# A change to a kernel

A Trainium2 kernel in raw Bass. Each change is traced through the code before it is run; then its result is given, and at the end why.

## The inputs

From the reference program:

~~~python
kernel_name = 'mk_recurrent_d1_jaxref_r8_88a42d'
~~~

The reference program's inputs, by name, type and shape:

~~~text
L0_attn_hidden_states: float32 [8, 512, 256]
L0_attn_Wq: float32 [256, 32, 64]
L0_attn_bq: float32 [32, 64]
L0_attn_Wk: float32 [256, 8, 64]
L0_attn_bk: float32 [8, 64]
L0_attn_Wv: float32 [256, 8, 64]
L0_attn_bv: float32 [8, 64]
L0_attn_Wo: float32 [32, 64, 256]
L0_attn_bo: float32 [256]
L0_attn_sinks: float32 [32]
L0_ffn_weight: float32 [256, 256]
L0_ffn_weight_scale: float32 []
L0_ffn_bias: float32 [256]
~~~

## The kernel

This version passes the check below. Parts that the changes do not touch are left out, as marked.

~~~python
from contextlib import ExitStack
import numpy as np
import concourse.bass as bass
import concourse.mybir as mybir
F32 = mybir.dt.float32
F32R = mybir.dt.float32r
BF16 = mybir.dt.bfloat16
U32 = mybir.dt.uint32
ALU = mybir.AluOpType
ACT = mybir.ActivationFunctionType
AX = mybir.AxisListType
P = 128
BATCH, SEQ, M = 8, 512, 256
HEADS, KV, D = 32, 8, 64
GROUP = HEADS // KV
TILES = SEQ // P
KT = M // P
HALF = D // 2
QUAD = P // HALF
QUADS = KV // QUAD
STEPS = BATCH * KV
NR = GROUP
DV = D + 1
V_SLOTS = KV + 1
W_K, W_V, W_Q = 0, QUADS * 2 * P, QUADS * 2 * P + KV * D
W_ALL = W_Q + KV * 2 * P
WINDOW = 128
WAVELENGTH = 150000.0
SCALE = D ** -0.25
LN_EPS = 1e-5
FP8_MAX, SCALE_EPS = 448.0, 1e-7
MASKED = -1e30
LOWEST = -3e38
EXPONENT_BITS = 0x7F800000
FP8_MIN_NORMAL = 2.0 ** -6
ROUND_TO_4_BITS = 1.5 * 2.0 ** 20
NP = 6
SIGMOID_LOWEST = -87.0
CHUNK = 1536
W_CHUNKS, O_CHUNKS = 2 * KT, 4
N_CHUNKS = W_CHUNKS + O_CHUNKS + 1
FIRST_CHUNKS = KT
Q_IN = 16 * 2
K_IN = 16 * 6
BLOCKS = [[k for k in (t - 1, t + 1, t) if 0 <= k < TILES] for t in range(TILES)]
FIRST = [sum(len(b) for b in BLOCKS[:t]) for t in range(TILES + 1)]
CUT = [sum(len(b) - 1 for b in BLOCKS[:t]) for t in range(TILES + 1)]
NB, NCUT = FIRST[-1], CUT[-1]
def upto(eng, sem, count):
    if count > 0:
        eng.wait_ge(sem, count)
def stand_apart(eng, passed):
    eng.sem_inc(passed, 1)
def back(step, q, n):
    return (step, q - n) if q >= n else (step - 1, q - n + TILES)
def real(step):
    return 0 <= step < STEPS
def window(q):
    k0 = max(q - 1, 0)
    return k0, (min(q + 1, TILES - 1) - k0 + 1) * P
def heads_of(q):
    return (0, 1, 2, 3) if q == TILES - 1 else (0, 2, 1, 3)
def chunk_at(n, k, q):
    if (k, q) in ((1, 2), (1, 3)):
        return ("k", 2 * n + 1, q - 2) if 0 <= n < BATCH else None
    if (k, q) in ((5, 3), (6, 1)):
        return ("k", 2 * n + 2, k - 5) if 0 <= n and n + 1 < BATCH else None
    if k == KV - 1 and q >= 1:
        return ("v", n + 1, q - 1) if n + 1 < BATCH else None
    if (k, q) == (0, 1):
        return ("v", n, TILES - 1) if 0 <= n < BATCH else None
    if (k, q) == (0, 2):
        return ("xq", n, 1) if 0 <= n < BATCH else None
    if (k, q) == (5, 2):
        return ("x", n + 1, 1) if n + 1 < BATCH else None
    return None
def gated_window_attention(nc, x, w_all, b_q, b_k, b_v, w_o, b_o, sinks, w_ffn, w_scale, b_ffn, rope_cos, rope_sin,
                           out):
    x_t = x.rearrange("b (t p) m -> b p t m", p=P)
    out_t = out.rearrange("b (t p) m -> b p t m", p=P)
    with ExitStack() as ctx:
        def sb(name, shape, dt):
            return ctx.enter_context(nc.sbuf_tensor(name, shape, dt))
# ... lines 84 to 137 left out
        junk = sb("junk", [P, 2, 3 * P], BF16)
        row_max = sb("row_max", [P, 2, 2, GROUP], F32)
        sink_exp = sb("sink_exp", [P, 2, TILES, GROUP], F32)
        stage = sb("stage", [P, 2 * CHUNK], F32)
        prob = stage[:, 0:NP * GROUP * P].rearrange("p (s n) -> p s n", s=NP)
        den = sb("den", [P, GROUP], F32)
        rden = sb("rden", [P, GROUP], F32)
        o_norm = sb("o_norm", [P, GROUP, D], F32)
        oT_hi = sb("oT_hi", [P, 2, KT * P], F32R)
        oT_lo = sb("oT_lo", [P, 2, KT * P], F32R)
        def bank(name):
            return ctx.enter_context(nc.psum_tensor(name, [P, 512], F32))
        ring = [bank(f"ring{i}") for i in range(3)]
# ... lines 151 to 153 left out
        pv = pv_bank[:, 0:GROUP * DV].rearrange("p (h d) -> p h d", h=GROUP)
        def sem(name):
            return ctx.enter_context(nc.semaphore(name))
# ... lines 157 to 161 left out
        s_w_lo_done = sem("w_lo_done")
# ... lines 163 to 218 left out
        s_max_pe = sem("max_pe")
        s_max_done = sem("max_done")
# ... lines 221 to 226 left out
        s_norm_self = sem("norm_self")
        s_norm_done = sem("norm_done")
        s_oT_pe = sem("oT_pe")
# ... lines 230 to 234 left out
        stage_in = [ctx.enter_context(nc.semaphore(f"stage_in{j}")) for j in range(2)]
# ... lines 236 to 247 left out
        FFN_CHUNK = W_CHUNKS
        def staged(n):
            width = chunks[n][1].shape[-1]
            return stage[:, (n % 2) * CHUNK:(n % 2) * CHUNK + width]
        def first_x(m):
            if m == 0:
                return x_in, s_x_got, 16
            return (gate, s_x_odd_got, 16 * (m // 2 + 1)) if m % 2 else (x_res, s_x_even_got, 16 * (m // 2))
        @block.sync
        def _(sp):
            def load_x(m):
                if m >= 3:
                    sp.wait_ge(s_ln_done, m - 1)
                buf, got, _ = first_x(m)
                sp.dma_start(buf[:, :, :], x_t[m]).then_inc(got, 16)
            def load_chunk(n):
                if n >= 2:
                    sp.wait_ge(s_w_lo_done, n - 1)
                sp.dma_start(staged(n), chunks[n][0]).then_inc(stage_in[n % 2], 16)
# ... lines 267 to 285 left out
            def highs_in(b):
                sp.wait_ge(s_qT_first_in, Q_IN * (b + 1))
                sp.wait_ge(s_qT_second_in, Q_IN * (b + 1))
                upto(sp, s_qT_high_in, 16 * b)
                sp.dma_start(qT_high[0:D, b % 2, :, :].bitcast(F32), qT_full[D:2 * D, b % 2, :, :].bitcast(F32)) \
                    .then_inc(s_qT_high_in, 16)
            def result(n, j):
                sp.wait_ge(s_fin_done, n * 2 + j + 1)
                sp.dma_start(out_t[n][:, 2 * j:2 * j + 2, :], x_res[:, 2 * j:2 * j + 2, :]).then_inc(s_out_put, 16)
# ... lines 295 to 342 left out
        def _(pool):
# ... lines 344 to 356 left out
            def rstd_of(i):
                pool.wait_ge(s_ln_stat, i + 1)
                nc.gpsimd.tensor_tensor(var_eps[:, :], moments[:, :, 1], eps[:, :], ALU.add).then_inc(s_ln_eps, 1)
                pool.wait_ge(s_ln_eps, i + 1)
                nc.gpsimd.tensor_tensor(rstd[:, :], var_eps[:, :], minus_half[:, :], ALU.pow).then_inc(s_ln_rstd, 1)
            def turn_even(a):
                pool.wait_ge(s_even_done, a + 1)
                upto(pool, s_qT_first_in, Q_IN * a)
                upto(pool, s_qT_second_in, Q_IN * a)
                nc.gpsimd.tensor_tensor(q_first[:, :], q_even[:, :], cos[:, :], ALU.mult).then_inc(s_rope, 1)
                nc.gpsimd.tensor_tensor(q_second[:, :], q_even[:, :], sin[:, :], ALU.mult).then_inc(s_rope, 1)
            def turn_odd(a):
                pool.wait_ge(s_odd_done, a + 1)
                nc.gpsimd.tensor_tensor(q_second_hi[:, :], q_odd[:, :], sin[:, :], ALU.mult).then_inc(s_rope, 1)
                pool.wait_ge(s_rope, 6 * a + 3)
                nc.gpsimd.tensor_tensor(q_first[:, :], q_first[:, :], q_second_hi[:, :], ALU.subtract) \
                    .then_inc(s_rope, 1)
            def turn_rest(a):
                nc.gpsimd.tensor_tensor(q_odd[:, :], q_odd[:, :], cos[:, :], ALU.mult).then_inc(s_rope, 1)
                pool.wait_ge(s_rope, 6 * a + 5)
                nc.gpsimd.tensor_tensor(q_second[:, :], q_second[:, :], q_odd[:, :], ALU.add).then_inc(s_rope, 1)
            def first_low(a):
                pool.wait_ge(s_first_hi, a + 1)
                nc.gpsimd.tensor_tensor(q_first[:, :], q_first[:, :], q_first_hi[:, :], ALU.subtract) \
                    .then_inc(s_first_lo, 1)
            def second_low(a):
                pool.wait_ge(s_second_hi, a + 1)
                nc.gpsimd.tensor_tensor(q_second[:, :], q_second[:, :], q_second_hi[:, :], ALU.subtract) \
                    .then_inc(s_second_lo, 1)
            def keys_sum(quad):
                pool.wait_ge(s_k_turned, 4 * quad + 4)
                nc.gpsimd.tensor_tensor(k_first[:, :], k_first[:, :], k_first_hi[:, :], ALU.subtract) \
                    .then_inc(s_k_summed, 1)
                nc.gpsimd.tensor_tensor(k_second[:, :], k_second[:, :], k_second_hi[:, :], ALU.add) \
                    .then_inc(s_k_summed, 1)
            def keys_low(quad):
                pool.wait_ge(s_k_hi, 2 * quad + 2)
                nc.gpsimd.tensor_tensor(k_first[:, :], k_first[:, :], k_first_hi[:, :], ALU.subtract) \
                    .then_inc(s_k_lo, 1)
                nc.gpsimd.tensor_tensor(k_second[:, :], k_second[:, :], k_second_hi[:, :], ALU.subtract) \
                    .then_inc(s_k_lo, 1)
            def finish(n, j):
                pool.wait_ge(s_gated, n * 2 + j + 1)
                pool.wait_ge(s_res_got, 16 * n + 16)
                nc.gpsimd.tensor_tensor(x_res[:, 2 * j:2 * j + 2, :], x_res[:, 2 * j:2 * j + 2, :],
                                        gate[:, 2 * j:2 * j + 2, :], ALU.add).then_inc(s_fin_done, 1)
            def cut(c, q):
                for n, k in enumerate(BLOCKS[q]):
                    if k == q:
                        continue
                    pool.wait_ge(s_exp_done, NB * c + FIRST[q] + n + 1)
                    sign = 1 if k > q else -1
                    pr = prob[:, q % 2 * 3 + n, :].rearrange("p (h n) -> p h n", h=GROUP)
                    stand_apart(pool, s_pool_passed)
                    nc.gpsimd.affine_select(out=pr, in_=pr, compare_op=ALU.is_ge, fill=0.0, base=0,
                                            pattern=[[0, GROUP], [sign, P]], channel_multiplier=-sign) \
                        .then_inc(s_cut_done, 1)
            def step(it):
# ... lines 415 to 417 left out
                new_keys = k in (2, 6) and quad < BATCH * QUADS
                for q in range(TILES):
                    if it < 0 and (it + 2) * TILES + q + 2 < BATCH:
                        rstd_of((it + 2) * TILES + q + 2)
                    if (k, q) == (1, 2) and 0 <= n < BATCH - 1:
                        rstd_of(n + BATCH)
                    if (k, q) == (6, 3) and new_keys:
                        keys_low(quad)
                    if real(it):
                        cut(it, q)
                    if q == 1 and real(a):
                        turn_even(a)
                        turn_odd(a)
                    if q == 2 and real(a):
                        turn_rest(a)
                        first_low(a)
                    if (k, q) in ((2, 0), (6, 2)) and new_keys:
                        keys_sum(quad)
                    if (k, q) == (2, 0) and new_keys:
                        keys_low(quad)
                    if q == 3 and real(a):
                        second_low(a)
                    if k == 0 and n >= 1 and q in (1, 3):
                        finish(n - 1, q // 2)
            rstd_of(0)
            rstd_of(1)
            for it in range(-2, STEPS + 1):
                step(it)
        @block.scalar
        def _(act):
            def chunk_high(n):
                act.wait_ge(stage_in[n % 2], 16 * (n // 2 + 1))
                if n == FFN_CHUNK:
                    act.wait_ge(s_const_in, 16 * len(consts))
                    nc.scalar.activation(staged(n), staged(n), ACT.Copy, scale=scale_w[:, 0:1]).then_inc(s_w_scaled, 1)
                    act.wait_ge(s_w_scaled, 1)
                nc.scalar.activation(chunks[n][1], staged(n), ACT.Copy).then_inc(s_w_hi_done, 1)
            act.wait_ge(s_id_ready, 3)
            nc.scalar.activation(ident_b[:, :], ident[:, :], ACT.Copy).then_inc(s_id_ready, 1)
            nc.scalar.activation(ident_r[:, :], ident[:, :], ACT.Copy).then_inc(s_id_ready, 1)
            def x_high(m, k):
                act.wait_ge(s_xT_pe, m * KT + k + 1)
                nc.scalar.activation(xT_hi[:, k, :], ring[2 - k][:, :], ACT.Copy).then_inc(s_xT_hi_done, 1)
            def xq_turned(m, k):
                act.wait_ge(s_xqT_pe, m * KT + k + 1)
                nc.scalar.activation(xqT[:, k, :], ring[2 - k][:, :], ACT.Copy).then_inc(s_xqT_done, 1)
            def scale_x(m):
                act.wait_ge(s_inv_ready, 1)
                act.wait_ge(s_xn_done, m + BATCH if m else 1)
                act.wait_ge(s_xT_pe, m * KT + KT)
                nc.scalar.activation(x_in[:, :, :], x_in[:, :, :], ACT.Copy, scale=inv_scale[:, 0:1]) \
                    .then_inc(s_x_scaled, 1)
            def ffn_exp(n, j):
                act.wait_ge(s_ffn_clamped, n * 2 + j + 1)
                nc.scalar.activation(ffn_e[:, :, :], ffn_e[:, :, :], ACT.Exp, scale=-1.0) \
                    .then_inc(s_ffn_exp, 1)
            def exps(c, q, n):
                act.wait_ge(s_score_pe, NB * c + FIRST[q] + n + 1)
                nc.scalar.activation(prob[:, q % 2 * 3 + n, :], score[(FIRST[q] + n) % 2][:, :], ACT.Exp) \
                    .then_inc(s_exp_done, 1)
            def even_out(a):
                act.wait_ge(s_q_pe, 2 * a + 1)
                upto(act, s_rope, 6 * (a - 1) + 2)
                nc.scalar.activation(q_even[:, :], ring[1][:, :], ACT.Identity,
                                     bias=q_bias[:, a % KV * 2:a % KV * 2 + 1]).then_inc(s_even_done, 1)
            def odd_out(a):
                act.wait_ge(s_q_pe, 2 * a + 2)
                upto(act, s_rope, 6 * a)
                nc.scalar.activation(q_odd[:, :], ring[1][:, :], ACT.Identity,
                                     bias=q_bias[:, a % KV * 2 + 1:a % KV * 2 + 2]).then_inc(s_odd_done, 1)
            def first_high(a):
                act.wait_ge(s_rope, 6 * a + 4)
                nc.scalar.activation(q_first_hi[:, :].bitcast(F32R), q_first[:, :], ACT.Copy).then_inc(s_first_hi, 1)
            def second_high(a):
                act.wait_ge(s_rope, 6 * a + 6)
                nc.scalar.activation(q_second_hi[:, :].bitcast(F32R), q_second[:, :], ACT.Copy) \
                    .then_inc(s_second_hi, 1)
            def keys_high(quad):
                act.wait_ge(s_k_summed, 2 * quad + 2)
                nc.scalar.activation(k_first_hi[:, :].bitcast(F32R), k_first[:, :], ACT.Copy).then_inc(s_k_hi, 1)
                nc.scalar.activation(k_second_hi[:, :].bitcast(F32R), k_second[:, :], ACT.Copy).then_inc(s_k_hi, 1)
            def max_rows(s, pair):
                act.wait_ge(s_max_turned_pe, 2 * s + pair + 1)
                for h in range(GROUP):
                    last = nc.scalar.activation(qT_high[D:D + NR, s % 2, h, pair * 2 * P:(pair + 1) * 2 * P],
                                                ring[2][0:NR, 0:2 * P], ACT.Copy, scale=ident[0:NR, h:h + 1])
                last.then_inc(s_max_rows_done, 1)
                act.wait_ge(s_neg_done, 2 * s + pair + 1)
                for h in range(GROUP):
                    col = s % KV * GROUP + h
                    last = nc.scalar.activation(sink_exp[:, s % 2, 2 * pair:2 * pair + 2, h],
                                                neg_parts[:, pair, :, h].bitcast(F32), ACT.Exp,
                                                bias=sink[:, col:col + 1])
                last.then_inc(s_sink_done, 1)
            def negated(s, pair):
                act.wait_ge(s_max_done, TILES * GROUP * s + 2 * GROUP * (pair + 1))
                upto(act, s_max_turned_pe, 2 * s + pair - 1)
                nc.scalar.activation(neg_parts[:, pair, :, :], row_max[:, pair, :, :], ACT.Copy, scale=-1.0) \
                    .then_inc(s_neg_done, 1)
            def o_high(c, q):
                act.wait_ge(s_oT_pe, TILES * c + q + 1)
                nc.scalar.activation(oT_hi[:, q % 2, :], ring[2][:, 0:KT * P], ACT.Copy).then_inc(s_oT_hi_done, 1)
            def step(it):
                n, k = it // KV, it % KV
                a, b = it + 2, it + 1
                quad = 2 * n + 1 + k // 4
                for q in range(TILES):
                    fill = (it + 2) * TILES + q
                    other = chunk_at(n, k, q)
                    if it == 0 and q == 0:
                        scale_x(0)
                        act.wait_ge(s_w_lo_done, N_CHUNKS)
                    if q == 0 and real(a):
                        even_out(a)
# ... lines 532 to 560 left out
                    if (k, q) == (6, 0) and 1 <= n + 1 < BATCH:
                        scale_x(n + 1)
                    if q == 0 and real(it):
                        negated(it, 1)
                    if q == 2 and real(b):
                        negated(b, 0)
            chunk_high(0)
            chunk_high(1)
            for k in range(KT):
                x_high(0, k)
            for it in range(-2, STEPS + 1):
                step(it)
        @block.vector
        def _(dve):
            def statistics(buf, tiles):
                for t in tiles:
                    nc.vector.bn_stats(stats[:, t, :], buf[:, t, :]).then_inc(s_ln_bn, 1)
# ... lines 578 to 591 left out
            def measure(m):
                dve.wait_ge(s_xn_done, m + 1)
                buf, _, _ = first_x(m)
                nc.vector.tensor_reduce(absmax[:, m:m + 1], buf[:, :, :], AX.XY, ALU.max,
                                        apply_absolute_value=True).then_inc(s_ln_done, 1)
            def chunk_low(n):
                dve.wait_ge(s_w_hi_done, n + 1)
                _, hi, lo = chunks[n]
                nc.vector.tensor_tensor(lo, staged(n), hi.bitcast(F32), ALU.subtract).then_inc(s_w_lo_done, 1)
# ... lines 601 to 617 left out
            def x_low(m, k):
                dve.wait_ge(s_xT_hi_done, KT * m + k + 1)
                nc.vector.tensor_tensor(xT_lo[:, k, :], ring[2 - k][:, :], xT_hi[:, k, :].bitcast(F32),
                                        ALU.subtract).then_inc(s_xT_lo_done, 1)
# ... lines 622 to 628 left out
            def ffn_clamp(n, j):
                dve.wait_ge(s_ffn_z, n * 2 + 2)
                dve.wait_ge(s_xq_done, n * 2 + 2)
                upto(dve, s_gate_done, n * 2 + j)
                nc.vector.tensor_scalar(ffn_e[:, :, :], gate[:, 2 * j:2 * j + 2, :], SIGMOID_LOWEST, None,
                                        ALU.max).then_inc(s_ffn_clamped, 1)
            def ffn_one_more(n, j):
                dve.wait_ge(s_ffn_exp, n * 2 + j + 1)
                nc.vector.tensor_scalar(ffn_e[:, :, :], ffn_e[:, :, :], 1.0, None, ALU.add).then_inc(s_ffn_sum, 1)
            def ffn_invert(n, j, part):
                if part == 0:
                    dve.wait_ge(s_ffn_sum, n * 2 + j + 1)
                e = ffn_e[:, part // 2, part % 2 * P:(part % 2 + 1) * P]
                nc.vector.reciprocal(e, e).then_inc(s_ffn_inverse, 1)
            def ffn_gate(n, j):
                dve.wait_ge(s_ffn_inverse, n * 8 + j * 4 + 4)
                pair = gate[:, 2 * j:2 * j + 2, :]
                nc.vector.tensor_tensor(pair, pair, ffn_e[:, :, :], ALU.mult).then_inc(s_gate_done, 1)
# ... lines 647 to 657 left out
            def keys_turn(quad, odd):
                dve.wait_ge(s_k_pe, 2 * quad + odd + 1)
                b = k_bias[:, quad % QUADS * 2 + odd:quad % QUADS * 2 + odd + 1]
                if odd:
                    parts = ((k_first_hi, sin), (k_second_hi, cos))
                else:
                    upto(dve, s_kT_in, K_IN * QUAD * quad)
                    parts = ((k_first, cos), (k_second, sin))
                for dst, turn in parts:
                    nc.vector.scalar_tensor_tensor(dst[:, :], ring[1][:, :], b, turn[:, :], ALU.add, ALU.mult) \
                        .then_inc(s_k_turned, 1)
            def values(m, t):
                dve.wait_ge(s_v_pe, TILES * m + t + 1)
                last = KV - 1 + m % 2
                nc.vector.tensor_tensor(v[:, 0:KV - 1, t, 0:D],
                                        ring[1][:, 0:(KV - 1) * D].rearrange("p (g d) -> p g d", d=D),
                                        v_bias[:, 0:(KV - 1) * D].rearrange("p (g d) -> p g d", d=D), ALU.add)
                nc.vector.tensor_tensor(v[:, last, t, 0:D], ring[1][:, (KV - 1) * D:], v_bias[:, (KV - 1) * D:],
                                        ALU.add).then_inc(s_v_done, 1)
            def maximum(b, q, h):
                dve.wait_ge(s_max_pe, TILES * GROUP * b + GROUP * q + heads_of(q).index(h) + 1)
                if q % 2 == 0 and h == 0:
                    upto(dve, s_neg_done, 2 * b + q // 2 - 2 + 1)
                k0, cols = window(q)
                m0 = (k0 - q + 1) * P
                stand_apart(dve, s_dve_passed)
                col = b % KV * GROUP + h
                nc.vector.tensor_tensor_reduce(junk[:, h % 2, 0:cols], ring[h % 2][:, 0:cols], mask[:, m0:m0 + cols],
                                               1.0, sink[:, col:col + 1], ALU.add, ALU.max,
                                               row_max[:, q // 2, q % 2, h:h + 1]).then_inc(s_max_done, 1)
            def normalised(c, q):
                i = TILES * c + q
                dve.wait_ge(s_sink_done, 2 * c + q // 2 + 1)
                dve.wait_ge(s_pv_pe, i + 1)
                nc.vector.tensor_tensor(den[:, :], pv[:, :, D], sink_exp[:, c % 2, q, :], ALU.add) \
                    .then_inc(s_norm_self, 1)
                dve.wait_ge(s_norm_self, 2 * i + 1)
                nc.vector.reciprocal(rden[:, :], den[:, :]).then_inc(s_norm_self, 1)
                dve.wait_ge(s_norm_self, 2 * i + 2)
                upto(dve, s_oT_pe, i)
                nc.vector.tensor_tensor(o_norm[:, :, :], pv[:, :, 0:D],
                                        rden[:, :].rearrange("p (h a) -> p h a", a=1).broadcast_to([P, GROUP, D]),
                                        ALU.mult).then_inc(s_norm_done, 1)
            def o_low(c, q):
                dve.wait_ge(s_oT_hi_done, TILES * c + q + 1)
                nc.vector.tensor_tensor(oT_lo[:, q % 2, :], ring[2][:, 0:KT * P], oT_hi[:, q % 2, :].bitcast(F32),
                                        ALU.subtract).then_inc(s_oT_lo_done, 1)
            def largest():
                dve.wait_ge(s_ln_done, BATCH)
                nc.vector.tensor_reduce(amax[:, :], absmax[:, :], AX.X, ALU.max).then_inc(s_amax_done, 1)
                dve.wait_ge(s_amax_pe, 1)
                nc.vector.tensor_reduce(scale_row[:, 0:1], ring[2][0:1, 0:P], AX.X, ALU.max).then_inc(s_amax_self, 1)
                dve.wait_ge(s_amax_self, 1)
                nc.vector.tensor_scalar(scale_row[:, 1:2], scale_row[:, 0:1], 1.0 / FP8_MAX, SCALE_EPS, ALU.mult,
                                        ALU.max).then_inc(s_amax_self, 1)
                dve.wait_ge(s_amax_self, 2)
                nc.vector.reciprocal(scale_row[:, 2:3], scale_row[:, 1:2]).then_inc(s_amax_self, 1)
                dve.wait_ge(s_scale_pe, 1)
                nc.vector.tensor_copy(inv_scale[:, :], ring[2][:, 0:1]).then_inc(s_inv_ready, 1)
            def beside(it, n, k, q):
                m = n + 1
                fill = (it + 2) * TILES + q
                if it < 0:
                    if fill + 2 < BATCH:
                        buf, got, count = first_x(fill + 2)
                        dve.wait_ge(got, count)
                        statistics(buf, range(TILES))
                        moments_of(fill + 2)
                    if 3 <= fill + 2 <= BATCH:
                        measure(fill + 1)
                    if fill == BATCH - 1:
                        largest()
                    return
                if (k, q) in ((0, 0), (0, 1)) and n == 0:
                    exponents(0, q)
                    quantise(0, q)
                if (k, q) in ((0, 1), (0, 3)) and n >= 1:
                    gated(n - 1, q // 2)
                if (k, q) in ((1, 0), (1, 1)) and m < BATCH:
                    if q == 0:
                        dve.wait_ge(s_x_got, 16 * (m + 1))
                    statistics(x_in, (2 * q, 2 * q + 1))
                    if q == 1:
                        moments_of(n + BATCH)
                if (k, q) in ((2, 1), (4, 1)) and m < BATCH:
                    normalise(n + BATCH, x_in, (k - 2, k - 1))
                if (k, q) in ((1, 0), (1, 2)) and n < BATCH:
                    ffn_bias_on(n, q // 2)
                if 2 <= k <= 5 and n < BATCH:
                    j, slot = k // 2 - 1, k % 2 * TILES + q
                    if slot == 0:
                        ffn_clamp(n, j)
                    elif slot == 2:
                        ffn_one_more(n, j)
                    elif 3 <= slot <= 6:
                        ffn_invert(n, j, slot - 3)
                    elif slot == 7:
                        ffn_gate(n, j)
                if k >= 6 and m < BATCH:
                    if (k, q) in ((6, 2), (7, 0)):
                        exponents(m, k - 6)
                    elif (k, q) in ((6, 3), (7, 1)):
                        quantise(m, k - 6)
            def step(it):
                n, k = it // KV, it % KV
                b = it + 1
                for q in range(TILES):
                    fill = (it + 2) * TILES + q
                    other = chunk_at(n, k, q)
                    r, tile = back(it + 1, q, 1)
                    if real(r):
                        maximum(r, tile, 0)
                    if other is not None:
                        if other[0] == "k":
                            keys_turn(other[1], other[2])
                        elif other[0] == "v":
                            values(other[1], other[2])
                        elif other[0] == "x":
                            x_low(other[1], 0)
                            x_low(other[1], 1)
                    beside(it, n, k, q)
                    for h in heads_of(tile)[1:]:
                        if real(r):
                            maximum(r, tile, h)
                    if real(back(it, q, 2)[0]):
                        o_low(*back(it, q, 2))
                    if real(back(it, q, 1)[0]):
                        normalised(*back(it, q, 1))
                    if it < 0 and fill + 2 < BATCH:
                        normalise(fill + 2, first_x(fill + 2)[0], range(TILES))
                    if it < 0 and fill + FIRST_CHUNKS < N_CHUNKS:
                        chunk_low(fill + FIRST_CHUNKS)
            nc.vector.memset(kT_low[D:D + 32, :, :].bitcast(F32), 1.0).then_inc(s_ones_ready, 1)
# ... lines 791 to 798 left out
            chunk_low(1)
            dve.wait_ge(s_const_in, 16 * len(consts))
            dve.wait_ge(s_x_odd_got, 16)
            statistics(gate, range(TILES))
# ... lines 803 to 810 left out
        def _(pe):
            def turn_x(m, k):
                for t in range(TILES):
                    last = nc.tensor.transpose(ring[2 - k][:, t * P:(t + 1) * P], x_in[:, t, k * P:(k + 1) * P],
                                               ident[:, :])
                last.then_inc(s_xT_pe, 1)
            def turn_xq(m, k):
                for t in range(TILES):
                    last = nc.tensor.matmul(ring[2 - k][:, t * P:(t + 1) * P], xq[:, t, k * P:(k + 1) * P],
                                            ident_b[:, :], start=True, stop=True)
                last.then_inc(s_xqT_pe, 1)
            def ffn(n, j):
                pe.wait_ge(s_xqT_done, n * KT + KT)
                for t in range(2):
                    tile = 2 * j + t
                    for k in range(KT):
                        for part in (ffn_hi, ffn_lo):
                            last = nc.tensor.matmul(ring[2][:, t * M:(t + 1) * M], xqT[:, k, tile * P:(tile + 1) * P],
                                                    part[:, k * M:(k + 1) * M], start=(k == 0 and part is ffn_hi),
                                                    stop=(k == KT - 1 and part is ffn_lo))
                last.then_inc(s_ffn_pe, 1)
            def project(col, done):
                products = [(w, xs, k) for k in range(KT)
                            for w, xs in ((w_hi, xT_hi), (w_lo, xT_hi), (w_hi, xT_lo))]
                for n, (w, xs, k) in enumerate(products):
                    last = nc.tensor.matmul(ring[1][:, :], w[:, k, col:col + P], xs[:, k, :], start=(n == 0),
                                            stop=(n == len(products) - 1))
                last.then_inc(done, 1)
            def project_values(t):
                products = [(xs, w, k) for k in range(KT)
                            for xs, w in ((xT_hi, w_hi), (xT_hi, w_lo), (xT_lo, w_hi))]
                for n, (xs, w, k) in enumerate(products):
                    last = nc.tensor.matmul(ring[1][:, :], xs[:, k, t * P:(t + 1) * P], w[:, k, W_V:W_V + KV * D],
                                            start=(n == 0), stop=(n == len(products) - 1))
                last.then_inc(s_v_pe, 1)
            def queries(a, odd):
                if odd:
                    pe.wait_ge(s_even_done, a + 1)
                else:
                    upto(pe, s_max_done, TILES * GROUP * (a - 1) - GROUP)
                    if a == KV * 0:
                        pe.wait_ge(s_k_turned, 4)
                    if a == 1:
                        pe.wait_ge(s_odd_done, 1)
                    if a == 2:
                        pe.wait_ge(s_w_lo_done, N_CHUNKS)
                project(W_Q + (a % KV * 2 + odd) * P, s_q_pe)
            def turn_max(s, pair):
                pe.wait_ge(s_neg_done, 2 * s + pair + 1)
                upto(pe, s_max_rows_done, 2 * s + pair)
                for t in range(2):
                    last = nc.tensor.matmul(ring[2][0:NR, t * P:(t + 1) * P], neg_parts[:, pair, t, :], ident_r[:, :],
                                            start=True, stop=True)
                last.then_inc(s_max_turned_pe, 1)
            def score_rows(b, q, h, it, slot):
                if q == 0 and h == 0:
                    pe.wait_ge(s_qT_first_in, Q_IN * (b + 1))
                    pe.wait_ge(s_qT_second_in, Q_IN * (b + 1))
                    pe.wait_ge(s_kT_in, K_IN * (b + 1))
                if h == 1:
                    other = chunk_at(it // KV, it % KV, slot)
                    if slot == 0 and real(it + 2):
                        pe.wait_ge(s_odd_done, it + 3)
                    elif other is not None:
                        ring1_read(other)
                done = TILES * GROUP * b + GROUP * q
                if h < 2:
                    upto(pe, s_max_done, done - (0 if h == 1 else 1 if q == 0 else 2))
                else:
                    pe.wait_ge(s_max_done, done + heads_of(q).index(h - 2) + 1)
                k0, cols = window(q)
                nc.tensor.matmul(ring[h % 2][:, 0:cols], qT_full[:, b % 2, h, q * P:(q + 1) * P],
                                 kT_high[:, b % 3, k0 * P:k0 * P + cols], start=True, stop=True).then_inc(s_max_pe, 1)
            def ring1_read(other):
                kind, i, j = other
                if kind == "k":
                    pe.wait_ge(s_k_turned, 4 * i + 2 * j + 2)
                elif kind == "v":
                    pe.wait_ge(s_v_done, TILES * i + j + 1)
                elif kind == "x":
                    pe.wait_ge(s_xT_lo_done, KT * i + KT)
                else:
                    pe.wait_ge(s_xqT_done, KT * i + KT)
            def scores(c, q, n):
                k, blk = BLOCKS[q][n], FIRST[q] + n
                if n == 0 and q == 0:
                    pe.wait_ge(s_qT_high_in, 16 * (c + 1))
                if n == 0 and q % 2 == 0:
                    pe.wait_ge(s_max_rows_done, 2 * c + q // 2 + 1)
                upto(pe, s_exp_done, NB * c + blk - 1)
                nc.tensor.matmul(score[blk % 2][:, :], kT_high[:, c % 3, k * P:(k + 1) * P],
                                 qT_full[:, c % 2, :, q * P:(q + 1) * P], start=True, stop=False)
                nc.tensor.matmul(score[blk % 2][:, :], kT_low[0:D + NR, c % 3, k * P:(k + 1) * P],
                                 qT_high[0:D + NR, c % 2, :, q * P:(q + 1) * P], start=False, stop=True) \
                    .then_inc(s_score_pe, 1)
            def weigh(c, q, h):
                if h == 0:
                    if c % KV == 0:
                        pe.wait_ge(s_v_done, TILES * (c // KV) + min(q + 2, TILES))
                    pe.wait_ge(s_exp_done, NB * c + FIRST[q + 1])
                    pe.wait_ge(s_cut_done, NCUT * c + CUT[q + 1])
                    upto(pe, s_norm_done, TILES * c + q)
                slot = c % KV if c % KV < KV - 1 else KV - 1 + c // KV % 2
                for n, k in enumerate(BLOCKS[q]):
                    last = nc.tensor.matmul(pv[:, h, :], prob[:, q % 2 * 3 + n, h * P:(h + 1) * P],
                                            v[:, slot, k, :], start=(n == 0), stop=(n == len(BLOCKS[q]) - 1))
                if h == GROUP - 1:
                    last.then_inc(s_pv_pe, 1)
            def turn_o(c, q):
                pe.wait_ge(s_norm_done, TILES * c + q + 1)
                upto(pe, s_oT_lo_done, TILES * c + q)
                o_flat = o_norm[:, :, :].rearrange("p h d -> p (h d)")
                for k in range(KT):
                    last = nc.tensor.transpose(ring[2][:, k * P:(k + 1) * P], o_flat[:, k * P:(k + 1) * P],
                                               ident[:, :])
                last.then_inc(s_oT_pe, 1)
            def out_project(c, q):
                fresh = c % KV == 0 and q % 2 == 0
                if fresh:
                    upto(pe, s_fin_read, (c // KV - 1) * 2 + q // 2 + 1)
                pe.wait_ge(s_oT_lo_done, TILES * c + q + 1)
                for k in range(KT):
                    for left, right in ((oT_hi, wo_hi), (oT_hi, wo_lo), (oT_lo, wo_hi)):
                        col = (c % KV * KT + k) * M
                        last = nc.tensor.matmul(acc[q // 2][:, (q % 2) * M:(q % 2 + 1) * M],
                                                left[:, q % 2, k * P:(k + 1) * P], right[:, col:col + M],
                                                start=fresh and k == 0 and left is oT_hi and right is wo_hi, stop=True,
                                                skip_group_check=True)
                last.then_inc(s_wo_pe, 1)
            def largest():
                pe.wait_ge(s_amax_done, 1)
                pe.wait_ge(s_max_rows_done, 1)
                nc.tensor.transpose(ring[2][0:1, 0:P], amax[:, :], ident[:, :]).then_inc(s_amax_pe, 1)
                pe.wait_ge(s_amax_self, 3)
                nc.tensor.matmul(ring[2][:, 0:1], ones[:, :], scale_row[:, 2:3], start=True, stop=True) \
                    .then_inc(s_scale_pe, 1)
# ... lines 947 to 961 left out
            def step(it):
                n, k = it // KV, it % KV
                b = it + 1
                for q in range(TILES):
# ... lines 966 to 968 left out
                    def ring2_free():
                        if real(c3[0]):
                            pe.wait_ge(s_oT_lo_done, TILES * c3[0] + c3[1] + 1)
                        elif it == 0 and q == 2:
                            pe.wait_ge(s_max_rows_done, 2)
                    def row(h):
                        if real(r):
                            score_rows(r, tile, h, it, q)
                    def weighed(h):
                        if real(c1[0]):
                            weigh(*c1, h)
                    def maxima_turn():
                        if q == 1 and real(it):
                            ring2_free()
                            if it == 0:
                                pe.wait_ge(s_inv_ready, 1)
                            turn_max(it, 1)
                        if q == 3 and real(b):
                            ring2_free()
                            turn_max(b, 0)
                    def heads_turn():
                        if real(c2[0]):
                            if q == 1 and real(it):
                                pe.wait_ge(s_max_rows_done, 2 * it + 2)
                            if q == 3 and real(b):
                                pe.wait_ge(s_max_rows_done, 2 * b + 1)
                            if other is not None and other[0] == "x":
                                pe.wait_ge(s_xT_lo_done, KT * other[1] + 1)
                            if other is not None and other[0] == "xq":
                                pe.wait_ge(s_xqT_done, KT * n + 1)
                            if (k, q) in ((1, 0), (1, 2)) and n < BATCH:
                                pe.wait_ge(s_ffn_z, 2 * n + q // 2 + 1)
                            turn_o(*c2)
                    if q == 0 and real(it + 2):
                        queries(it + 2, 0)
                    if real(it):
                        scores(it, q, 0)
                        scores(it, q, 1)
                    if q == 0 and real(it + 2):
                        queries(it + 2, 1)
                    def extra():
                        if other is not None:
                            if other[0] == "x":
                                pe.wait_ge(s_xn_done, other[1] + BATCH)
                                ring2_free()
                                turn_x(other[1], 0)
                            if other[0] == "xq":
                                pe.wait_ge(s_xq_done, 2 * n + 2)
                                ring2_free()
                                turn_xq(n, 0)
                            other_chunk(other, r, tile)
                        if (k, q) in ((1, 0), (1, 2)) and 0 <= n < BATCH:
                            ring2_free()
                            ffn(n, q // 2)
                    if q == 0:
                        weighed(0)
                        extra()
                        row(0)
                        weighed(1)
                        row(1)
                        weighed(2)
                        row(2)
                    else:
                        row(0)
                        maxima_turn()
                        extra()
                        if it == -1 and q == 3:
                            largest()
                        weighed(0)
                        if real(it) and len(BLOCKS[q]) > 2:
                            scores(it, q, 2)
                        row(2)
                        weighed(1)
                        row(1)
                        weighed(2)
                    heads_turn()
                    row(3)
                    weighed(3)
                    if real(c3[0]):
                        out_project(*c3)
            pe.wait_ge(s_id_ready, 5)
            pe.wait_ge(s_ones_ready, 2)
            pe.wait_ge(s_xn_done, 1)
            turn_x(0, 0)
            turn_x(0, 1)
            pe.wait_ge(s_xT_lo_done, KT)
            pe.wait_ge(s_w_lo_done, FIRST_CHUNKS)
            project(W_K, s_k_pe)
            pe.wait_ge(s_k_turned, 2)
# ... lines 1058 to 1060 left out
def kernel(L0_attn_hidden_states, L0_attn_Wq, L0_attn_bq, L0_attn_Wk, L0_attn_bk, L0_attn_Wv, L0_attn_bv, L0_attn_Wo,
# ... lines 1062 to 1064 left out
    def host(a):
        return np.asarray(a)
# ... lines 1067 to 1085 left out
    args = [nc.dram_tensor(n, a.shape, mybir.dt.from_np(a.dtype), kind="ExternalInput").ap()
            for n, a in arrays.items()]
    out = nc.dram_tensor("out", (BATCH, SEQ, M), F32, kind="ExternalOutput").ap()
# ... lines 1089 to 1092 left out
~~~

## The check

Each version is built for the chip and then run in the instruction-level simulator with its race detector on. The run must end, and the outputs must be finite and agree with the reference within bounds. A version can fail by a data race, a semaphore race, a deadlock, NaN or inf, wrong values, a read of memory that it has not written, or a refusal by the build. The simulator fills memory that was never written with NaN and refuses most reads of bytes that still belong to an earlier tile.

## Change 1, to the kernel above

~~~diff
--- before.py
+++ after.py
@@ -58,8 +58,6 @@
 def window(q):
     k0 = max(q - 1, 0)
     return k0, (min(q + 1, TILES - 1) - k0 + 1) * P
-def heads_of(q):
-    return (0, 1, 2, 3) if q == TILES - 1 else (0, 2, 1, 3)
 def chunk_at(n, k, q):
     if (k, q) in ((1, 2), (1, 3)):
         return ("k", 2 * n + 1, q - 2) if 0 <= n < BATCH else None
@@ -74,6 +72,8 @@
     if (k, q) == (5, 2):
         return ("x", n + 1, 1) if n + 1 < BATCH else None
     return None
+def heads_at(it, q):
+    return (0, 2, 1, 3) if q == 0 or chunk_at(it // KV, it % KV, q) is not None else (0, 1, 2, 3)
 def gated_window_attention(nc, x, w_all, b_q, b_k, b_v, w_o, b_o, sinks, w_ffn, w_scale, b_ffn, rope_cos, rope_sin,
                            out):
     x_t = x.rearrange("b (t p) m -> b p t m", p=P)
@@ -141,7 +141,7 @@
         stage = sb("stage", [P, 2 * CHUNK], F32)
         prob = stage[:, 0:NP * GROUP * P].rearrange("p (s n) -> p s n", s=NP)
         den = sb("den", [P, GROUP], F32)
-        rden = sb("rden", [P, GROUP], F32)
+        rden = sb("rden", [P, 2, GROUP], F32)
         o_norm = sb("o_norm", [P, GROUP, D], F32)
         oT_hi = sb("oT_hi", [P, 2, KT * P], F32R)
         oT_lo = sb("oT_lo", [P, 2, KT * P], F32R)
@@ -421,22 +421,22 @@
                         rstd_of((it + 2) * TILES + q + 2)
                     if (k, q) == (1, 2) and 0 <= n < BATCH - 1:
                         rstd_of(n + BATCH)
-                    if (k, q) == (6, 3) and new_keys:
-                        keys_low(quad)
                     if real(it):
                         cut(it, q)
                     if q == 1 and real(a):
                         turn_even(a)
                         turn_odd(a)
-                    if q == 2 and real(a):
-                        turn_rest(a)
-                        first_low(a)
                     if (k, q) in ((2, 0), (6, 2)) and new_keys:
                         keys_sum(quad)
                     if (k, q) == (2, 0) and new_keys:
                         keys_low(quad)
+                    if q == 2 and real(a):
+                        first_low(a)
+                        turn_rest(a)
                     if q == 3 and real(a):
                         second_low(a)
+                    if (k, q) == (6, 3) and new_keys:
+                        keys_low(quad)
                     if k == 0 and n >= 1 and q in (1, 3):
                         finish(n - 1, q // 2)
             rstd_of(0)
@@ -514,6 +514,13 @@
                 upto(act, s_max_turned_pe, 2 * s + pair - 1)
                 nc.scalar.activation(neg_parts[:, pair, :, :], row_max[:, pair, :, :], ACT.Copy, scale=-1.0) \
                     .then_inc(s_neg_done, 1)
+            def o_scaled(c, q):
+                i = TILES * c + q
+                act.wait_ge(s_norm_self, 2 * i + 2)
+                upto(act, s_oT_pe, i)
+                for h in range(GROUP):
+                    last = nc.scalar.activation(o_norm[:, h, :], pv[:, h, 0:D], ACT.Copy, scale=rden[:, q % 2, h:h + 1])
+                last.then_inc(s_norm_done, 1)
             def o_high(c, q):
                 act.wait_ge(s_oT_pe, TILES * c + q + 1)
                 nc.scalar.activation(oT_hi[:, q % 2, :], ring[2][:, 0:KT * P], ACT.Copy).then_inc(s_oT_hi_done, 1)
@@ -564,6 +571,8 @@
                         negated(it, 1)
                     if q == 2 and real(b):
                         negated(b, 0)
+                    if real(back(it, q, 1)[0]):
+                        o_scaled(*back(it, q, 1))
             chunk_high(0)
             chunk_high(1)
             for k in range(KT):
@@ -674,8 +683,8 @@
                                         v_bias[:, 0:(KV - 1) * D].rearrange("p (g d) -> p g d", d=D), ALU.add)
                 nc.vector.tensor_tensor(v[:, last, t, 0:D], ring[1][:, (KV - 1) * D:], v_bias[:, (KV - 1) * D:],
                                         ALU.add).then_inc(s_v_done, 1)
-            def maximum(b, q, h):
-                dve.wait_ge(s_max_pe, TILES * GROUP * b + GROUP * q + heads_of(q).index(h) + 1)
+            def maximum(b, q, h, order):
+                dve.wait_ge(s_max_pe, TILES * GROUP * b + GROUP * q + order.index(h) + 1)
                 if q % 2 == 0 and h == 0:
                     upto(dve, s_neg_done, 2 * b + q // 2 - 2 + 1)
                 k0, cols = window(q)
@@ -692,12 +701,8 @@
                 nc.vector.tensor_tensor(den[:, :], pv[:, :, D], sink_exp[:, c % 2, q, :], ALU.add) \
                     .then_inc(s_norm_self, 1)
                 dve.wait_ge(s_norm_self, 2 * i + 1)
-                nc.vector.reciprocal(rden[:, :], den[:, :]).then_inc(s_norm_self, 1)
-                dve.wait_ge(s_norm_self, 2 * i + 2)
-                upto(dve, s_oT_pe, i)
-                nc.vector.tensor_tensor(o_norm[:, :, :], pv[:, :, 0:D],
-                                        rden[:, :].rearrange("p (h a) -> p h a", a=1).broadcast_to([P, GROUP, D]),
-                                        ALU.mult).then_inc(s_norm_done, 1)
+                upto(dve, s_norm_done, i - 1)
+                nc.vector.reciprocal(rden[:, q % 2, :], den[:, :]).then_inc(s_norm_self, 1)
             def o_low(c, q):
                 dve.wait_ge(s_oT_hi_done, TILES * c + q + 1)
                 nc.vector.tensor_tensor(oT_lo[:, q % 2, :], ring[2][:, 0:KT * P], oT_hi[:, q % 2, :].bitcast(F32),
@@ -765,8 +770,9 @@
                     fill = (it + 2) * TILES + q
                     other = chunk_at(n, k, q)
                     r, tile = back(it + 1, q, 1)
+                    order = heads_at(it, q)
                     if real(r):
-                        maximum(r, tile, 0)
+                        maximum(r, tile, 0, order)
                     if other is not None:
                         if other[0] == "k":
                             keys_turn(other[1], other[2])
@@ -775,12 +781,16 @@
                         elif other[0] == "x":
                             x_low(other[1], 0)
                             x_low(other[1], 1)
+                    if real(r):
+                        maximum(r, tile, order[1], order)
+                        maximum(r, tile, order[2], order)
+                        if order[1] == 1:
+                            maximum(r, tile, 3, order)
                     beside(it, n, k, q)
-                    for h in heads_of(tile)[1:]:
-                        if real(r):
-                            maximum(r, tile, h)
                     if real(back(it, q, 2)[0]):
                         o_low(*back(it, q, 2))
+                    if real(r) and order[1] == 2:
+                        maximum(r, tile, 3, order)
                     if real(back(it, q, 1)[0]):
                         normalised(*back(it, q, 1))
                     if it < 0 and fill + 2 < BATCH:
@@ -821,6 +831,8 @@
                 last.then_inc(s_xqT_pe, 1)
             def ffn(n, j):
                 pe.wait_ge(s_xqT_done, n * KT + KT)
+                if n == 0:
+                    pe.wait_ge(s_w_lo_done, FFN_CHUNK + 1)
                 for t in range(2):
                     tile = 2 * j + t
                     for k in range(KT):
@@ -853,7 +865,7 @@
                     if a == 1:
                         pe.wait_ge(s_odd_done, 1)
                     if a == 2:
-                        pe.wait_ge(s_w_lo_done, N_CHUNKS)
+                        pe.wait_ge(s_w_lo_done, W_CHUNKS)
                 project(W_Q + (a % KV * 2 + odd) * P, s_q_pe)
             def turn_max(s, pair):
                 pe.wait_ge(s_neg_done, 2 * s + pair + 1)
@@ -862,7 +874,7 @@
                     last = nc.tensor.matmul(ring[2][0:NR, t * P:(t + 1) * P], neg_parts[:, pair, t, :], ident_r[:, :],
                                             start=True, stop=True)
                 last.then_inc(s_max_turned_pe, 1)
-            def score_rows(b, q, h, it, slot):
+            def score_rows(b, q, h, it, slot, order):
                 if q == 0 and h == 0:
                     pe.wait_ge(s_qT_first_in, Q_IN * (b + 1))
                     pe.wait_ge(s_qT_second_in, Q_IN * (b + 1))
@@ -874,10 +886,12 @@
                     elif other is not None:
                         ring1_read(other)
                 done = TILES * GROUP * b + GROUP * q
-                if h < 2:
-                    upto(pe, s_max_done, done - (0 if h == 1 else 1 if q == 0 else 2))
+                if h == 0:
+                    upto(pe, s_max_done, done - GROUP + heads_at(*back(it, slot, 1)).index(2) + 1)
+                elif h == 1:
+                    upto(pe, s_max_done, done)
                 else:
-                    pe.wait_ge(s_max_done, done + heads_of(q).index(h - 2) + 1)
+                    pe.wait_ge(s_max_done, done + order.index(h - 2) + 1)
                 k0, cols = window(q)
                 nc.tensor.matmul(ring[h % 2][:, 0:cols], qT_full[:, b % 2, h, q * P:(q + 1) * P],
                                  kT_high[:, b % 3, k0 * P:k0 * P + cols], start=True, stop=True).then_inc(s_max_pe, 1)
@@ -926,6 +940,8 @@
                 last.then_inc(s_oT_pe, 1)
             def out_project(c, q):
                 fresh = c % KV == 0 and q % 2 == 0
+                if c == 0 and q == 0:
+                    pe.wait_ge(s_w_lo_done, N_CHUNKS)
                 if fresh:
                     upto(pe, s_fin_read, (c // KV - 1) * 2 + q // 2 + 1)
                 pe.wait_ge(s_oT_lo_done, TILES * c + q + 1)
@@ -973,7 +989,7 @@
                             pe.wait_ge(s_max_rows_done, 2)
                     def row(h):
                         if real(r):
-                            score_rows(r, tile, h, it, q)
+                            score_rows(r, tile, h, it, q, heads_at(it, q))
                     def weighed(h):
                         if real(c1[0]):
                             weigh(*c1, h)
@@ -999,13 +1015,6 @@
                             if (k, q) in ((1, 0), (1, 2)) and n < BATCH:
                                 pe.wait_ge(s_ffn_z, 2 * n + q // 2 + 1)
                             turn_o(*c2)
-                    if q == 0 and real(it + 2):
-                        queries(it + 2, 0)
-                    if real(it):
-                        scores(it, q, 0)
-                        scores(it, q, 1)
-                    if q == 0 and real(it + 2):
-                        queries(it + 2, 1)
                     def extra():
                         if other is not None:
                             if other[0] == "x":
@@ -1020,30 +1029,43 @@
                         if (k, q) in ((1, 0), (1, 2)) and 0 <= n < BATCH:
                             ring2_free()
                             ffn(n, q // 2)
-                    if q == 0:
-                        weighed(0)
-                        extra()
-                        row(0)
-                        weighed(1)
-                        row(1)
-                        weighed(2)
-                        row(2)
-                    else:
-                        row(0)
-                        maxima_turn()
+                    def third():
+                        if real(it) and len(BLOCKS[q]) > 2:
+                            scores(it, q, 2)
+                    if q == 0 and real(it + 2):
+                        queries(it + 2, 0)
+                    if real(it):
+                        scores(it, q, 0)
+                    row(0)
+                    if real(it):
+                        scores(it, q, 1)
+                    if q == 0 and real(it + 2):
+                        queries(it + 2, 1)
+                    maxima_turn()
+                    if heads_at(it, q)[1] == 2:
                         extra()
                         if it == -1 and q == 3:
                             largest()
                         weighed(0)
-                        if real(it) and len(BLOCKS[q]) > 2:
-                            scores(it, q, 2)
+                        third()
                         row(2)
                         weighed(1)
                         row(1)
                         weighed(2)
-                    heads_turn()
-                    row(3)
-                    weighed(3)
+                        heads_turn()
+                        weighed(3)
+                        row(3)
+                    else:
+                        row(1)
+                        extra()
+                        weighed(0)
+                        third()
+                        row(2)
+                        weighed(1)
+                        row(3)
+                        weighed(2)
+                        heads_turn()
+                        weighed(3)
                     if real(c3[0]):
                         out_project(*c3)
             pe.wait_ge(s_id_ready, 5)
~~~

### Trace

Step 1. Hunks in order.
- `heads_of` is replaced by `heads_at(it, q)`: order (0,2,1,3) if q is 0 or a chunk exists, else (0,1,2,3).
- `rden` becomes [P, 2, GROUP].
- Pool: `first_low` goes before `turn_rest`, `keys_sum` before both, and `keys_low` at (6,3) goes after `second_low`.
- ScalarE gains `o_scaled` (waits `s_norm_self`, `s_oT_pe`; reads pv and `rden`, writes `o_norm`, increments `s_norm_done`), at slot end.
- VectorE: `maximum` takes `order`. `normalised` loses the multiply and its waits on `s_norm_self` 2i+2 and `s_oT_pe`, and gains `upto(dve, s_norm_done, i - 1)`.
- VectorE step: maxima `order[1]` and `order[2]` move before `beside`; maximum 3 goes before `beside` or after `o_low`.
- PE: `s_w_lo_done` waits are split over queries, `ffn` and `out_project`; `score_rows` counts change; the slot is reordered.

Step 2. Are weights complete under the smaller waits? W_K=0, W_V=512, W_Q=1024, W_ALL=3072, CHUNK=1536, so four W chunks match `W_CHUNKS`=4. Queries 0 and 1 use columns 1024 to 1535, inside the first two chunks. Query 2 waits for 4. FFN is chunk 4 and waits for 5. Output weights wait for `N_CHUNKS`=9 at c=0, q=0. `prob` shares bytes with `stage`, and ScalarE keeps `act.wait_ge(s_w_lo_done, N_CHUNKS)` at it=0. That closes it.

Step 3. Pool order. `first_low` needs `s_first_hi`, whose producer waits for `s_rope` 6a+4, reached by `turn_odd` in slot 1. It touches `q_first` and `q_first_hi`; `turn_rest` touches `q_odd` and `q_second`. At (6,2) `keys_sum` needs `s_k_turned`, from keys turned by (6,1) or in the preamble. `keys_low` still follows `keys_sum`. No printed line forms a cycle; ScalarE's placement of the highs is left out.

Step 4. Is `o_scaled` ordered? For tile i, VectorE raises `s_norm_self` to 2i+1 (den) and 2i+2 (reciprocal). ScalarE waits for 2i+2, so the two engines do not read the pv bank together. PE's `weigh` of tile i+1 waits for `s_norm_done` i+1, so pv is not overwritten early. `rden[:, q % 2, :]` is rewritten only after `s_norm_done` reaches i-1, meaning tile i-2 was scaled. `o_norm` is protected by `upto(act, s_oT_pe, i)`. The four activations share one increment on the last; the Trainium skill's PSUM page gives ScalarE a strict FIFO queue. The scale is a [P,1] fp32 SBUF operand, as `inv_scale[:, 0:1]` is. Placement relative to `o_high` and `exps` is in left-out lines.

Step 5. Ring counts. Let done = 16b+4q. Order (0,2,1,3): row 2 waits done+1, row 1 done, row 3 `order.index(1)+1`=3, done+3. Order (0,1,2,3): row 2 waits done+1, row 3 done+2. Row 0 waits for the previous tile's head 2: done-2 or done-1 by that slot's order. Each ring is free when written, and PE's row order equals VectorE's in both branches.

Step 6. VectorE's move of two maxima ahead of `beside`: can `beside` hold something that PE needs before it issues those rows? For `ffn_bias_on` at (1,0): PE does row 0, `extra` with `ffn`, row 2, row 1, then `heads_turn` waits `s_ffn_z`. VectorE does maxima 0, 2, 1, then `beside`. No cycle there, since PE's wait comes after rows 2 and 1.

Step 7. The other member of `beside` with a PE partner is `largest()`, run when `fill == BATCH - 1` = 7. With fill=(it+2)*4+q, that is it=-1, q=3. There n=-1 and k=7, so `chunk_at(-1, 7, 3)` gives ("v", 0, 2), since n+1=0 < BATCH. The order is (0,2,1,3). `back(0, 3, 1)` is (0, 2), so r=0 is real and tile=2.

Step 8. PE in that slot. `real(it)` is false, so no scores. `row(0)` raises `s_max_pe` from 8 to 9. `maxima_turn` calls `turn_max(0, 0)`. Then `extra()` projects values. Next:
`if it == -1 and q == 3: largest()`
whose first line is `pe.wait_ge(s_amax_done, 1)`. Only afterwards come `weighed(0)`, `third()` and `row(2)`. Hence `s_max_pe` stays at 9 until `s_amax_done` reaches 1.

Step 9. VectorE in that slot. `maximum(0, 2, 0, order)` waits for 16*0+4*2+0+1=9, which is met. `values(0, 2)` follows, fed by `extra`. Now comes `maximum(r, tile, order[1], order)`, that is head 2: it waits for `s_max_pe` >= 0+8+`order.index(2)`+1 = 10. `beside(it, n, k, q)` stands behind this in VectorE's queue. Its `largest()` holds `nc.vector.tensor_reduce(amax...)...then_inc(s_amax_done, 1)`.

Step 10. Could another increment release either side? The printed `s_max_pe` increment is the one in `score_rows`, and all rows pass through PE's one program order; two earlier tiles give 8 and this `row(0)` the ninth. `s_amax_done` is raised in VectorE's `largest`, called from `beside` at fill 7. The left-out VectorE preamble cannot sensibly do it, since `largest` first waits `s_ln_done` >= BATCH and its printed call is this one. The Trainium skill's PSUM page describes VectorE's queue as strict FIFO, so the reduction cannot pass the waiting maximum. PE reorders only weight loads, so `row(2)` cannot pass either.

Step 11. Did the version before avoid it? VectorE did maximum 0, values, then `beside` with `largest`, and only then the remaining heads. PE had `largest` before `row(2)` as well. The order agreed there; now the two queues disagree.

Step 12. Does anything earlier fail? Slots 1 and 2 of it=-1 have r=0, tiles 0 and 1, with chunks ("v",0,0) and ("v",0,1). PE issues rows 0, 2, 1, 3 without a wait on the displaced `beside` work, which there is statistics and `measure`. `o_scaled` is not real before it=0. No earlier race appears in the printed lines.

Step 13. Weighing. PE waits for `s_amax_done` 1 before row 2, while VectorE waits for `s_max_pe` 10, which row 2 supplies, before raising `s_amax_done`. Both are on a straight path in the warm-up step it=-1, slot 3, on every schedule. Possible placement trouble around `o_scaled` would come only later. The forecast is a deadlock.

Verdict before the run: it deadlocks (chance of passing: 3 in 100).

### Result

The version deadlocked.

~~~text
DeadlockException: Deadlock detected!
simulate(): machine quiescent with 5 timeline(s) still parked — deadlock:
  Core 0: DVE waits for PE, PE waits for DVE.
  Core 0: DVE is stuck at I-10046 (EventSemaphore, just before kernel.py:694): max_pe (Sem162) is 9 and must be >= 10. PE I-16244 (Matmult, kernel.py:896) would add 1, but comes 3 instructions after I-16239, where PE is stuck; 1014 more instructions would add to it.
  Core 0: PE is stuck at I-16239 (EventSemaphore, just before kernel.py:959): amax_done (Sem118) is 0 and must be >= 1. DVE I-10052 (TensorReduce, kernel.py:712) would add 1, but comes 6 instructions after I-10046, where DVE is stuck.
  Core 0: PL is stuck at I-1639 (EventSemaphore, just before kernel.py:411): exp_done (Sem167) is 0 and must be >= 1. ACT I-4020 (Activation, kernel.py:476) would add 1, but comes 4 instructions after I-4013, where ACT is stuck; 639 more instructions would add to it.
  Core 0: ACT is stuck at I-4013 (EventSemaphore, just before kernel.py:468): inv_ready (Sem122) is 0 and must be >= 1. DVE I-10060 (TensorCopy, kernel.py:721) would add 1, but comes 10 instructions after I-10046, where DVE is stuck.
  Core 0: SP is stuck at I-136 (EventSemaphore, just before kernel.py:283): score_pe (Sem166) is 0 and must be >= 10. PE I-16261 (Matmult, kernel.py:917) would add 1, but comes 16 instructions after I-16239, where PE is stuck; 639 more instructions would add to it.
~~~

## Trying a fix

Steps 8 to 10 found this fault. In the message, DVE is stuck with `max_pe` at 9 needing 10, and PE with `amax_done` at 0 needing 1. Calling `largest()` after `row(1)` on PE agrees with VectorE's new order and leaves its early maxima in place.

~~~diff
--- before.py
+++ after.py
@@ -1045,6 +1045,4 @@
                     if heads_at(it, q)[1] == 2:
                         extra()
-                        if it == -1 and q == 3:
-                            largest()
                         weighed(0)
                         third()
@@ -1052,4 +1050,6 @@
                         weighed(1)
                         row(1)
+                        if it == -1 and q == 3:
+                            largest()
                         weighed(2)
                         heads_turn()
~~~

PE now issues heads 0, 2 and 1 before waiting for `s_amax_done`; VectorE takes those maxima, then enters `largest()`. Head 3 follows on both sides. Rows 2 and 1 use rings 0 and 1, so ring 2 keeps its owner, and `s_inv_ready` still guards the next `turn_max`. The remaining risk lies later, where ScalarE's left-out order meets `o_scaled`; printed counts for `rden`, pv and `o_norm` close, so a pass is likely. Chance of passing: 85 in 100.

The patched version passed the check.

The pass confirms that moving one PE call, in the single slot where it runs, removes the cycle; the patched version was not run on a chip. It cures the fault: no wait is added or weakened, and VectorE's early maxima stay. It gives up only the call's place ahead of `weighed(0)`, `third()`, `weighed(1)` and rows 2 and 1. `largest()` is called nowhere else on PE in the printed lines. The forecast's remark on ScalarE's order concerned left-out lines; the pass shows no failure there but tests no hunk alone.

## Why change 1 failed

The rule is that two in-order queues deadlock when each waits for an increment that stands behind the other's wait. It rests on the code's waits and on the Trainium skill's PSUM page, which gives VectorE a strict FIFO and keeps matmuls in program order. Before the change, VectorE reached `beside` ahead of the remaining heads, as PE reached its own call. A chip would hang too (not run).

The trace in hindsight. The forecast was right, by the real cause. Steps 8 and 9 decided it, and step 11 correctly names what protected the older order. Step 7 is too narrow where it calls `largest()` the other member of `beside` with a PE partner: PE also waits for `s_xn_done`, `s_xq_done` and `s_fin_read`, and by their names `normalise`, `quantise` and `gated`, which `beside` calls too, likely raise them (their bodies are left out). The forecast does not rest on that. Step 2's claim that two chunks cover queries 0 and 1 rests on the left-out chunk list, and steps 3 and 4 leave ScalarE placements open. Step 10 sets the left-out VectorE preamble aside by argument; the message backs it by naming the reduction behind the parked wait. The patched version keeps `o_scaled`, the two-slot `rden` and the split weight waits, so the doubts of steps 2 to 4 did not fail its check; on a chip they were not run.

To carry over. When a wait on one in-order engine moves across work that another engine waits for, lay the two queues side by side in every slot where both occur, one-off warm-up slots included, and check that the producers of the two waits do not each stand behind the other's wait.
